# A change to a kernel

A Trainium2 kernel in Tile for eight cores. Each change is traced through the code before it is run; then its result is given, and at the end why.

## The inputs

From the reference program:

~~~python
kernel_name = 'mk_adaln_d1_jaxref_r4_281666'
~~~

The reference program's inputs, by name, type and shape, before any split over the cores:

~~~text
L0_attn_x: bfloat16 [1, 4096, 256]
L0_attn_Wq: bfloat16 [256, 256]
L0_attn_bq: bfloat16 [256]
L0_attn_Wk: bfloat16 [2, 256, 256]
L0_attn_bk: bfloat16 [2, 256]
L0_attn_Wv: bfloat16 [2, 256, 256]
L0_attn_bv: bfloat16 [2, 256]
L0_attn_Wo: bfloat16 [256, 256]
L0_attn_bo: bfloat16 [256]
L0_attn_ln_g: bfloat16 [256]
L0_attn_ln_b: bfloat16 [256]
L0_ffn_gate_w: bfloat16 [256, 8]
L0_ffn_bias: bfloat16 [8]
L0_ffn_up_w: bfloat16 [8, 256, 1024]
L0_ffn_up_b: bfloat16 [8, 1024]
L0_ffn_down_w: bfloat16 [8, 1024, 256]
L0_ffn_down_b: bfloat16 [8, 256]
L0_ffn_sw_up: bfloat16 [256, 1024]
L0_ffn_sb_up: bfloat16 [1024]
L0_ffn_sw_down: bfloat16 [1024, 256]
L0_ffn_sb_down: bfloat16 [256]
L0_c: bfloat16 [1, 256]
L0_wmod: bfloat16 [256, 1536]
~~~

## The kernel

This version passes the check below.

~~~python
import concourse.bass as bass
from concourse import mybir
from concourse.libnrt import PhysicalAddress, get_dma_mask_from_physical, logical_to_physical_core_id
F32 = mybir.dt.float32
BF = mybir.dt.bfloat16
I32 = mybir.dt.int32
U32 = mybir.dt.uint32
ACT = mybir.ActivationFunctionType
ALU = mybir.AluOpType
AX = mybir.AxisListType
ET = mybir.EngineType
GROUPS = [list(range(8))]
def input_shard_spec():
    return {"L0_attn_x": (None, ("core_a", "core_b", "hbm"), None)}
def kernel(tc, ins, outs):
    nc = tc.nc
    with (
        tc.sbuf_pool(name="sb", bufs=1) as sb,
        tc.sbuf_pool(name="wk", bufs=2) as wk,
        tc.psum_pool(name="ps", bufs=2) as ps,
        tc.manual_schedule(engines={ET.PE, ET.Activation, ET.DVE, ET.Pool}),
    ):
        _body(tc, nc, ins, outs[0], sb, wk, ps)
def _body(tc, nc, I, out, sb, wk, ps):
    V, S, G, P = nc.vector, nc.scalar, nc.gpsimd, nc.tensor
    def T(shape, dt, name):
        return sb.tile(shape, dt, name=name)
    def PS(tag, name, dt=F32):
        return ps.tile([128, 512 if dt == F32 else 1024], dt, name=name, tag=tag, bufs=4 if tag == "v" else 2)
    def MM(o, l, r, start=True, stop=True, **k):
        return P.matmul(o, lhsT=l, rhs=r, start=start, stop=stop, **k)
    cc_ = T([128, 2], BF, "ccol")
    nc.scalar.dma_start(out=cc_[:], in_=I["L0_c"].rearrange("o (k p) -> p (o k)", p=128), allow_slow_non_contiguous=True)
    x = T([128, 4, 256], BF, "x")
    nc.sync.dma_start(out=x[:], in_=I["L0_attn_x"][0].rearrange("(p t) c -> p t c", t=4))
    W = T([128, 6, 2, 256], BF, "W")
    nc.sync.dma_start(out=W[:, 0:2], in_=I["L0_attn_Wk"].rearrange("j (k p) c -> p j k c", p=128))
    wmod = T([128, 2, 1536], BF, "wmod")
    wmv = I["L0_wmod"].rearrange("(k p) n -> p k n", p=128)
    nc.sync.dma_start(out=wmod[:, :, 0:768], in_=wmv[:, :, 0:768])
    nc.sync.dma_start(out=W[:, 2:4], in_=I["L0_attn_Wv"].rearrange("j (k p) c -> p j k c", p=128))
    nc.sync.dma_start(out=W[:, 5], in_=I["L0_attn_Wo"].rearrange("(k p) c -> p k c", p=128))
    nc.sync.dma_start(out=W[:, 4], in_=I["L0_attn_Wq"].rearrange("(k p) c -> p k c", p=128))
    nc.sync.dma_start(out=wmod[:, :, 768:1536], in_=wmv[:, :, 768:1536])
    swu = T([128, 2, 1024], BF, "swu")
    nc.sync.dma_start(out=swu[:], in_=I["L0_ffn_sw_up"].rearrange("(k p) n -> p k n", p=128))
    swd = T([128, 8, 256], BF, "swd")
    nc.sync.dma_start(out=swd[:], in_=I["L0_ffn_sw_down"].rearrange("(k p) n -> p k n", p=128))
    gw = T([128, 2, 8], BF, "gw")
    nc.sync.dma_start(out=gw[:], in_=I["L0_ffn_gate_w"].rearrange("(k p) e -> p k e", p=128))
    gbr = T([128, 8], BF, "gbr")
    nc.sync.dma_start(out=gbr[:], in_=I["L0_ffn_bias"].rearrange("(o c) -> o c", o=1).to_broadcast([128, 8]))
    rows = T([72, 128], BF, "rows")
    nc.sync.dma_start(out=rows[0:64, :], in_=I["L0_ffn_up_b"].rearrange("e (a b) -> (e a) b", b=128))
    nc.sync.dma_start(out=rows[64:72, :], in_=I["L0_ffn_sb_up"].rearrange("(a b) -> a b", b=128))
    db = T([9, 256], BF, "db")
    nc.sync.dma_start(out=db[0:8, :], in_=I["L0_ffn_down_b"][:, :])
    nc.sync.dma_start(out=db[8:9, :], in_=I["L0_ffn_sb_down"].rearrange("(o c) -> o c", o=1))
    ones = T([128, 128], BF, "ones")
    G.memset(ones[:], 1.0)
    bq5 = T([128, 1280], BF, "bq5")
    V.memset(bq5[:, 0:512], 0.0)
    V.memset(bq5[:, 512:1280], 0.0)
    e0 = T([128, 128], BF, "e0")
    G.memset(e0[:], 0.0)
    G.memset(e0[0:1, :], 1.0)
    G.dma_start(out=bq5[0:1, 0:512], in_=I["L0_attn_bk"].rearrange("(o j) c -> o (j c)", o=1))
    id16 = T([128, 128], BF, "id16")
    G.affine_select(out=id16[:], in_=ones[:], pattern=[[-1, 128]], compare_op=ALU.is_equal, fill=0.0, base=0, channel_multiplier=1)
    epsc = T([128, 1], F32, "epsc")
    G.memset(epsc[:], 1e-5)
    half = T([128, 1], F32, "half")
    G.memset(half[:], 0.5)
    mhalf = T([128, 2], F32, "mhalf")
    G.memset(mhalf[:], -0.5)
    G.dma_start(out=bq5[0:1, 512:1024], in_=I["L0_attn_bv"].rearrange("(o j) c -> o (j c)", o=1))
    vecs = T([128, 6], BF, "vecs")
    G.dma_start(out=vecs[:, 0:2], in_=I["L0_attn_ln_g"].rearrange("(k p) -> p k", p=128), allow_slow_non_contiguous=True)
    def warm(n, tag="s"):
        pwarm = PS(tag, "pwarm")
        for _ in range(n):
            MM(pwarm[:].rearrange("p (a b) -> p a b", b=128), ones[:], ones[:].unsqueeze(1).to_broadcast([128, 4, 128]))
    warm(6)
    sc = T([128, 2], BF, "sc")
    S.activation(sc[:], cc_[:], ACT.Silu)
    scf = T([128, 2], F32, "scf")
    st1 = T([128, 4, 6], F32, "st1")
    ag1 = T([128, 4, 2], F32, "ag1")
    ve1 = T([128, 4], F32, "ve1")
    rs1 = T([128, 4], F32, "rs1")
    xn = T([128, 4, 256], BF, "xn")
    for h in (0, 2):
        for t in (h, h + 1):
            V.bn_stats(st1[:, t], x[:, t])
        for t in (h, h + 1):
            V.bn_aggr(ag1[:, t], st1[:, t])
        V.tensor_scalar(ve1[:, h:h + 2], ag1[:, h:h + 2, 1], 1e-5, None, ALU.add)
        G.tensor_tensor(rs1[:, h:h + 2], ve1[:, h:h + 2], mhalf[:], ALU.pow)
    WT = T([128, 2, 4, 256], BF, "WT")
    WqT = T([128, 2, 256], BF, "WqT")
    WoT = T([128, 2, 256], BF, "WoT")
    def wprep(j, src, tag="v"):
        pw = PS(tag, "pw")
        pw3 = pw[:].rearrange("p (a b) -> p a b", b=256)
        for ch in range(2):
            for dh in range(2):
                o = pw3[:, ch, dh * 128:(dh + 1) * 128]
                dg = (ch == dh) and j < 5
                MM(o, src[:, dh, ch * 128:(ch + 1) * 128], id16[:], start=True, stop=not dg)
                if dg:
                    MM(o, id16[:], id16[:], start=False, stop=True)
        return pw3
    pks = [PS("v", "pk") for _ in range(2)]
    for t in range(2):
        MM(pks[t][:], e0[:], bq5[:, 0:512], start=True, stop=False)
    for j in range(2):
        S.copy(WT[:, :, j], wprep(j, W[:, j]))
    mod = T([128, 12], F32, "mod")
    pm = PS("k", "pm")
    def modcols(lo, hi):
        for i in range(lo, hi):
            for k in range(2):
                MM(pm[:, i:i + 1], wmod[:, k, i * 128:(i + 1) * 128], sc[:, k:k + 1], start=(k == 0), stop=(k == 1))
    modcols(0, 6)
    S.copy(mod[:, 0:2], pm[:, 0:2])
    S.activation(mod[:, 2:4], pm[:, 2:4], ACT.Identity, bias=1.0)
    S.copy(mod[:, 4:6], pm[:, 4:6])
    gg = T([128, 2], F32, "gg")
    gsg = T([128, 2], F32, "gsg")
    gmg = T([128, 2], F32, "gmg")
    G.tensor_scalar(gsg[:], mod[:, 4:6], 0.0, 2.0, ALU.is_ge, ALU.mult)
    G.tensor_scalar(gsg[:], gsg[:], 1.0, None, ALU.subtract)
    G.tensor_tensor(gmg[:], mod[:, 4:6], gsg[:], ALU.mult)
    G.tensor_scalar(gmg[:], gmg[:], 0.25, None, ALU.max)
    G.tensor_tensor(gg[:], gmg[:], gsg[:], ALU.mult)
    G.dma_start(out=bq5[0:1, 1024:1280], in_=I["L0_attn_bq"].rearrange("(o c) -> o c", o=1))
    for t in range(4):
        V.tensor_scalar(xn[:, t], x[:, t], ag1[:, t, 0:1], rs1[:, t:t + 1], ALU.subtract, ALU.mult)
    hT = T([128, 2, 512], BF, "hT")
    phs = [PS("s", "ph", BF) for _ in range(2)]
    for h in range(2):
        for k in range(2):
            for t in (2 * h, 2 * h + 1):
                P.transpose(phs[k][:, t * 128:(t + 1) * 128], xn[:, t, k * 128:(k + 1) * 128], id16[:])
        if h == 0:
            for t in (2, 3):
                pk = PS("v", "pk")
                pks.append(pk)
                MM(pk[:], e0[:], bq5[:, 0:512], start=True, stop=False)
        cs = slice(h * 256, (h + 1) * 256)
        S.activation(hT[:, 0, cs], phs[0][:, cs], ACT.Identity, bias=mod[:, 0:1], scale=mod[:, 2:3])
        V.tensor_scalar(hT[:, 1, cs], phs[1][:, cs], mod[:, 3:4], mod[:, 1:2], ALU.mult, ALU.add)
    kk = T([128, 4, 512], BF, "kk")
    vv = T([128, 4, 512], BF, "vv")
    ss = T([128, 4, 32], F32, "ss")
    rss = T([128, 4, 32], F32, "rss")
    nk = T([128, 4, 32], F32, "nk")
    rk = T([128, 4, 32], F32, "rk")
    qr = T([128, 4, 256], BF, "qr")
    q5 = T([128, 4, 256], BF, "q5")
    qs = T([128, 4, 256], BF, "qs")
    qh = T([128, 4, 256], BF, "qh")
    kr = [wk.tile([128, 512], BF, name="kr", tag="kr", bufs=4) for _ in range(4)]
    sq = [wk.tile([128, 512], BF, name="sq", tag="sq", bufs=4) for _ in range(4)]
    def h16(ap):
        return ap.rearrange("p (a b) -> p a b", b=16)
    def qf(tl, h):
        return tl[:, 2 * h:2 * h + 2].rearrange("p a b -> p (a b)")
    def projx(pp, t, rhs, last=True):
        for k in range(2):
            MM(pp, hT[:, k, t * 128:(t + 1) * 128], rhs[k], start=False, stop=(last and k == 1))
    krhs = [WT[:, k, 0:2].rearrange("p a b -> p (a b)") for k in range(2)]
    vrhs = [WT[:, k, 2:4].rearrange("p a b -> p (a b)") for k in range(2)]
    ws5 = T([128, 2, 256], BF, "ws5")
    for t in range(4):
        projx(pks[t][:], t, krhs)
        S.activation(kr[t][:], pks[t][:], ACT.Silu)
    for k in range(2):
        V.tensor_scalar(ws5[:, k], W[:, 5, k], gg[:, k:k + 1], None, ALU.mult)
    lnf = T([128, 2], F32, "lnf")
    V.tensor_copy(lnf[:], vecs[:, 0:2])
    pw3q = wprep(4, W[:, 4], "s")
    S.copy(WqT[:], pw3q)
    pw3v = [wprep(2, W[:, 2], "k"), wprep(3, W[:, 3], "k")]
    S.copy(WT[:, :, 2], pw3v[0])
    S.copy(WT[:, :, 3], pw3v[1])
    pw3o = wprep(5, ws5, "s")
    def kadd(t):
        V.tensor_scalar(kk[:, t], kr[t][:], 0.5, None, ALU.add)
    def ksq(t, e):
        e.tensor_tensor(sq[t][:], kk[:, t], kk[:, t], ALU.mult)
    def kred(t):
        V.tensor_reduce(ss[:, t], h16(sq[t][:]), AX.X, ALU.add)
    kadd(0)
    ksq(0, G)
    kadd(1)
    ksq(1, V)
    kred(1)
    kadd(2)
    mask = T([128, 8, 16], BF, "mask")
    mtmp = T([128, 8, 16], BF, "mtmp")
    G.affine_select(out=mtmp[:], in_=ones[:].rearrange("p (a b) -> p a b", b=16), pattern=[[-16, 8], [0, 16]], compare_op=ALU.is_ge, fill=0.0, base=0, channel_multiplier=1)
    ksq(2, G)
    kadd(3)
    ksq(3, V)
    kred(0)
    kred(3)
    kred(2)
    V.reciprocal(rss[:], ss[:])
    G.affine_select(out=mask[:], in_=mtmp[:], pattern=[[16, 8], [0, 16]], compare_op=ALU.is_ge, fill=0.0, base=15, channel_multiplier=-1)
    G.dma_start(out=vecs[:, 2:4], in_=I["L0_attn_ln_b"].rearrange("(k p) -> p k", p=128), allow_slow_non_contiguous=True)
    G.dma_start(out=vecs[:, 4:6], in_=I["L0_attn_bo"].rearrange("(k p) -> p k", p=128), allow_slow_non_contiguous=True)
    pqs = []
    for h in range(2):
        pq = PS("k", "pq") if h == 0 else PS("s", "pq")
        pqs.append(pq)
        for t in range(2):
            o = pq[:, t * 256:(t + 1) * 256]
            for k in range(2):
                MM(o, hT[:, k, (2 * h + t) * 128:(2 * h + t + 1) * 128], WqT[:, k], start=(k == 0), stop=False)
            MM(o, e0[:], bq5[:, 1024:1280], start=False, stop=True)
        S.activation(qf(qr, h), pq[:], ACT.Silu)
    dmy = T([128, 1], F32, "dmy")
    S.activation(dmy[:], epsc[:], ACT.Sqrt)
    S.activation(nk[:], ss[:], ACT.Sqrt)
    pvs = []
    for t in (3, 0, 1, 2):
        pv = PS("v", "pv")
        MM(pv[:], e0[:], bq5[:, 512:1024], start=True, stop=False)
        projx(pv[:], t, vrhs)
        pvs.append(pv)
    pvs = pvs[1:] + pvs[:1]
    pm2 = PS("k", "pm2")
    for i in range(6, 10):
        for k in range(2):
            MM(pm2[:, i:i + 1], wmod[:, k, i * 128:(i + 1) * 128], sc[:, k:k + 1], start=(k == 0), stop=(k == 1))
    pub = PS("k", "pub", BF)
    P.transpose(pub[:, 0:72], rows[:], id16[0:72, 0:72])
    ub = T([128, 72], F32, "ub")
    for h in range(2):
        V.tensor_scalar(qf(q5, h), qf(qr, h), 0.5, None, ALU.add)
    m01 = T([128, 2], F32, "m01")
    V.tensor_reduce(m01[:, 0:1], mask[:, 0:8:2, 0], AX.X, ALU.add)
    V.tensor_reduce(m01[:, 1:2], mask[:, 1:8:2, 0], AX.X, ALU.add)
    V.scalar_tensor_tensor(rk[:], nk[:], 1e-6, rss[:], ALU.subtract, ALU.mult)
    S.copy(vv[:, 3], pvs[3][:])
    S.copy(mod[:, 6:8], pm2[:, 6:8])
    S.activation(mod[:, 8:10], pm2[:, 8:10], ACT.Identity, bias=1.0)
    S.copy(ub[:], pub[:, 0:72])
    kh3 = T([128, 512], BF, "kh3")
    cent = T([128, 2, 256], BF, "cent")
    cbase = T([128, 256], BF, "cbase")
    G.memset(cbase[:], -1.0 / 256.0)
    for k in range(2):
        G.affine_select(out=cent[:, k], in_=cbase[:], pattern=[[-1, 256]], compare_op=ALU.not_equal, fill=255.0 / 256.0, base=128 * k, channel_multiplier=1)
    lnb = T([128, 2, 128], BF, "lnb")
    bog = T([128, 2], F32, "bog")
    dgb = T([128, 2, 128], BF, "dgb")
    G.tensor_tensor(bog[:], vecs[:, 4:6], gg[:], ALU.mult)
    for k in range(2):
        G.tensor_copy(lnb[:, k], vecs[:, 2 + k:3 + k].to_broadcast([128, 128]))
    G.tensor_tensor(h16(kh3[:]), h16(kk[:, 3]), rk[:, 3].unsqueeze(2).to_broadcast([128, 32, 16]), ALU.mult)
    S.copy(WoT[:], pw3o)
    Wg = T([128, 2, 256], BF, "Wg")
    for k in range(2):
        S.mul(Wg[:, k], pw3o[:, k], lnf[:, k:k + 1])
    pst = PS("s", "pst")
    pst3 = pst[:, 0:128].rearrange("p (g d) -> p g d", d=32)
    def vsc(t):
        V.tensor_tensor(h16(vv[:, t]), h16(pvs[t][:]), rk[:, t].unsqueeze(2).to_broadcast([128, 32, 16]), ALU.mult)
    def states(t):
        for g in range(4):
            for q in range(4):
                c = g * 128 + q * 32
                kt = kh3[:, c:c + 32] if t == 3 else kk[:, t, c:c + 32]
                MM(pst3[32 * q:32 * q + 32, g], vv[:, t, c:c + 32], kt, start=(t == 0 and g == 0), stop=(t == 2), skip_group_check=True)
    for t in range(3):
        vsc(t)
    for t in (0, 1, 3, 2):
        states(t)
    S.activation(qf(qs, 0), qf(q5, 0), ACT.Square)
    S.activation(qf(qs, 1), qf(q5, 1), ACT.Square)
    mskd = T([128, 4, 16], F32, "mskd")
    mine = T([128, 4, 16], BF, "mine")
    V.tensor_scalar(mskd[:], pst3[:, :, 0:16], m01[:, 0:1], None, ALU.mult)
    V.scalar_tensor_tensor(mine[:], pst3[:, :, 16:32], m01[:, 1:2], mskd[:], ALU.mult, ALU.add)
    every = T([128, 8, 64], BF, "every")
    full = T([128, 8, 4, 256], BF, "full")
    with tc.collective(replica_groups=GROUPS, shared_outs=[every[:]], sems=1) as cc:
        (recv,) = cc.sems
        cc.remote_dma_broadcast_einops(every[:], mine[:].rearrange("p g d -> p (g d)"), remote_sem=recv, repeat="R p f -> S p R f")
        cc.wait_inc(recv, 16, acquire=[every[:]])
    ssq = T([128, 4, 16], F32, "ssq")
    rsq = T([128, 4, 16], F32, "rsq")
    nq = T([128, 4, 16], F32, "nq")
    rq = T([128, 4, 16], F32, "rq")
    def q16(tl, h):
        return tl[:, 2 * h:2 * h + 2].rearrange("p t (a b) -> p t a b", b=16)
    for h in range(2):
        V.tensor_reduce(ssq[:, 2 * h:2 * h + 2], q16(qs, h), AX.X, ALU.add)
    V.reciprocal(rsq[:], ssq[:])
    WX = T([128, 2, 512], BF, "WX")
    pc = PS("k", "pc")
    pc3 = pc[:].rearrange("p (a b) -> p a b", b=256)
    for m in range(2):
        for k in range(2):
            MM(pc3[:, m], cent[:, k, m * 128:(m + 1) * 128], Wg[:, k], start=(k == 0), stop=(k == 1))
    S.copy(WX[:, :, 0:256], pc3)
    pcg = PS("k", "pcg")
    for k in range(2):
        G.tensor_scalar(dgb[:, k], id16[:], bog[:, k:k + 1], None, ALU.mult)
    for o in range(2):
        for k in range(2):
            MM(pcg[:, o * 128:(o + 1) * 128], lnb[:, k], WoT[:, k, o * 128:(o + 1) * 128], start=(k == 0), stop=False)
        MM(pcg[:, o * 128:(o + 1) * 128], ones[:], dgb[:, o], start=False, stop=True)
    warm(4, "k")
    cga = T([128, 256], F32, "cga")
    S.copy(cga[:], pcg[:, 0:256])
    S.activation(nq[:], ssq[:], ACT.Sqrt)
    V.scalar_tensor_tensor(rq[:], nq[:], 1e-6, rsq[:], ALU.subtract, ALU.mult)
    def qhat(h, e):
        e.tensor_tensor(q16(qh, h), q16(q5, h), rq[:, 2 * h:2 * h + 2].unsqueeze(3).to_broadcast([128, 2, 16, 16]), ALU.mult)
    for k in range(2):
        G.tensor_copy(WX[:, k, 256:512], cent[:, k])
    qhat(0, V)
    qhat(1, G)
    xc = T([128, 4, 256], F32, "xc")
    for t in range(4):
        G.tensor_tensor(xc[:, t], x[:, t], cga[:], ALU.add)
    scb = T([128, 2, 128], BF, "scb")
    iota8 = T([128, 8], F32, "iota8")
    kc = T([128, 9], F32, "kc")
    w9b = T([128, 4, 9], BF, "w9b")
    on8 = T([128, 8], F32, "on8")
    G.iota(iota8[:], pattern=[[1, 8]], base=0, channel_multiplier=0, allow_small_or_imprecise_dtypes=True)
    G.iota(kc[:], pattern=[[1, 9]], base=1, channel_multiplier=0, allow_small_or_imprecise_dtypes=True)
    G.memset(w9b[:], 1.0)
    G.memset(on8[:], 1.0)
    for k in range(2):
        G.tensor_copy(scb[:, k], sc[:, k:k + 1].to_broadcast([128, 128]))
    G.memset(full[:], 0.0)
    pss = PS("s", "pss")
    for r in range(8):
        MM(pss[:, 0:64], id16[:], every[:, r], start=(r == 0), stop=(r == 7))
    s0 = T([128, 32], F32, "s0")
    sp = T([128, 2, 16], F32, "sp")
    V.tensor_scalar(s0[:], pss[:, 0:32], 1.0 / (4096.0 * 4096.0), None, ALU.mult)
    V.tensor_tensor(sp[:].rearrange("p a b -> p (a b)"), s0[:], pss[:, 32:64], ALU.mult)
    ST = T([128, 2, 8, 16], BF, "ST")
    for a in range(2):
        V.tensor_tensor(ST[:, a], mask[:], sp[:, a].unsqueeze(1).to_broadcast([128, 8, 16]), ALU.mult)
    qT = T([128, 4, 2, 128], BF, "qT")
    for h in range(2):
        pqt = PS("k", "pqt", BF)
        for t in range(2):
            for a in range(2):
                P.transpose(pqt[:, (2 * t + a) * 128:(2 * t + a + 1) * 128], qh[:, 2 * h + t, a * 128:(a + 1) * 128], id16[:])
        (S.copy if h == 0 else V.tensor_copy)(qT[:, 2 * h:2 * h + 2].rearrange("p t a b -> p (t a b)"), pqt[:, 0:512])
    MS = T([128, 2, 512], BF, "MS")
    for a in range(2):
        pms = PS("s", "pms")
        MM(pms[:], ST[:, a].rearrange("p a b -> p (a b)"), WX[:, a])
        for lo in (256, 0):
            (S.copy if a == 0 else V.tensor_copy)(MS[:, a, lo:lo + 256], pms[:, lo:lo + 256])
    x1 = T([128, 4, 256], F32, "x1")
    va = T([128, 4, 2], F32, "va")
    stv = T([128, 6], F32, "stv")
    sdA = T([128, 4], F32, "sdA")
    rsA = T([128, 4], F32, "rsA")
    st2 = T([128, 4, 6], F32, "st2")
    ag2 = T([128, 4, 2], F32, "ag2")
    sdB = T([128, 4], F32, "sdB")
    rsB = T([128, 4], F32, "rsB")
    nbB = T([128, 4], F32, "nbB")
    xn2 = T([128, 4, 256], BF, "xn2")
    h2T = T([128, 2, 512], BF, "h2T")
    junk = T([128, 256], BF, "junk")
    pys = []
    for t in range(4):
        py = PS("v", "py")
        for lo in (256, 0):
            for a in range(2):
                MM(py[:, lo:lo + 256], qT[:, t, a], MS[:, a, lo:lo + 256], start=(a == 0), stop=(a == 1))
        pys.append(py)
        if t == 1:
            V.bn_stats(stv[:], py[:, 256:512])
            V.bn_aggr(va[:, t], stv[:])
        else:
            S.activation(junk[:], py[:, 256:512], ACT.Square, scale=0.0625, accum_out=va[:, t, 1:2])
        if t % 2 == 1:
            S.activation(sdA[:, t - 1:t + 1], va[:, t - 1:t + 1, 1], ACT.Sqrt, bias=epsc[:])
    def x1stat(t):
        V.scalar_tensor_tensor(x1[:, t], pys[t][:, 0:256], rsA[:, t:t + 1], xc[:, t], ALU.mult, ALU.add)
    def h2tr(h, ph):
        for k in range(2):
            for t in range(2):
                P.transpose(ph[k][:, t * 128:(t + 1) * 128], xn2[:, 2 * h + t, k * 128:(k + 1) * 128], id16[:])
    def h2ev(h, k, ph, e):
        o, i = h2T[:, k, h * 256:(h + 1) * 256], ph[k][:, 0:256]
        if e is S:
            S.activation(o, i, ACT.Identity, bias=mod[:, 6 + k:7 + k], scale=mod[:, 8 + k:9 + k])
        else:
            V.tensor_scalar(o, i, mod[:, 8 + k:9 + k], mod[:, 6 + k:7 + k], ALU.mult, ALU.add)
    warm(6, "s")
    V.reciprocal(rsA[:, 0:2], sdA[:, 0:2])
    x1stat(0)
    x1stat(1)
    V.bn_stats(st2[:, 0], x1[:, 0])
    V.bn_stats(st2[:, 1], x1[:, 1])
    V.bn_aggr(ag2[:, 0], st2[:, 0])
    V.reciprocal(rsA[:, 2:4], sdA[:, 2:4])
    V.bn_aggr(ag2[:, 1], st2[:, 1])
    x1stat(2)
    S.activation(sdB[:, 0:2], ag2[:, 0:2, 1], ACT.Sqrt, bias=epsc[:])
    V.reciprocal(rsB[:, 0:2], sdB[:, 0:2])
    x1stat(3)
    V.scalar_tensor_tensor(nbB[:, 0:2], ag2[:, 0:2, 0], -1.0, rsB[:, 0:2], ALU.mult, ALU.mult)
    V.bn_stats(st2[:, 2], x1[:, 2])
    for t in range(2):
        S.activation(xn2[:, t], x1[:, t], ACT.Identity, bias=nbB[:, t:t + 1], scale=rsB[:, t:t + 1])
    V.bn_stats(st2[:, 3], x1[:, 3])
    for t in (2, 3):
        V.bn_aggr(ag2[:, t], st2[:, t])
    S.activation(sdB[:, 2:4], ag2[:, 2:4, 1], ACT.Sqrt, bias=epsc[:])
    pwx = PS("k", "pwx")
    for t in range(2):
        for _ in range(2):
            MM(pwx[:].rearrange("p (a b) -> p a b", b=256), ones[:], xn2[:, t].unsqueeze(1).to_broadcast([128, 2, 256]))
    ph0 = [PS("s", "ph2", BF), PS("s", "ph2", BF)]
    h2tr(0, ph0)
    h2ev(0, 0, ph0, S)
    V.reciprocal(rsB[:, 2:4], sdB[:, 2:4])
    for t in (2, 3):
        V.tensor_scalar(xn2[:, t], x1[:, t], ag2[:, t, 0:1], rsB[:, t:t + 1], ALU.subtract, ALU.mult)
    h2ev(0, 1, ph0, V)
    ph1 = [PS("k", "ph2", BF), PS("k", "ph2", BF)]
    h2tr(1, ph1)
    h2ev(1, 0, ph1, S)
    S.activation(dmy[:], epsc[:], ACT.Gelu)
    h2ev(1, 1, ph1, V)
    pz = PS("s", "pz")
    for t in range(4):
        for k in range(2):
            MM(pz[:, t * 8:t * 8 + 8], h2T[:, k, t * 128:(t + 1) * 128], gw[:, k], start=(k == 0), stop=(k == 1))
    zz = T([128, 4, 8], F32, "zz")
    V.tensor_tensor(zz[:], pz[:, 0:32].rearrange("p (a b) -> p a b", b=8), gbr[:].unsqueeze(1).to_broadcast([128, 4, 8]), ALU.add)
    th = T([128, 4, 8], F32, "th")
    S.activation(th[:], zz[:], ACT.Tanh, scale=0.5)
    sg = T([128, 4, 8], F32, "sg")
    V.tensor_scalar(sg[:], th[:], 0.5, 0.5, ALU.mult, ALU.add)
    m8 = T([128, 4, 8], F32, "m8")
    i8 = T([128, 4, 8], U32, "i8")
    for t in range(4):
        V.max(m8[:, t], sg[:, t])
    for t in range(4):
        V.max_index(i8[:, t], m8[:, t], sg[:, t])
    fi = T([128, 4, 2], F32, "fi")
    V.tensor_copy(fi[:], i8[:, :, 0:2])
    oh = T([128, 2, 4, 8], F32, "oh")
    for s in range(2):
        V.tensor_tensor(oh[:, s], iota8[:].unsqueeze(1).to_broadcast([128, 4, 8]), fi[:, :, s:s + 1].to_broadcast([128, 4, 8]), ALU.is_equal)
    msk = T([128, 4, 8], BF, "msk")
    V.tensor_tensor(msk[:], oh[:, 0], oh[:, 1], ALU.add)
    pcnt = PS("s", "pcnt")
    pgb = PS("k", "pgb")
    ha = T([128, 8, 512], BF, "ha")
    def up(w, m, bias):
        pu = PS("v", "pu")
        for k in range(2):
            MM(pu[:], w[:, k, m * 128:(m + 1) * 128], h2T[:, k], start=(k == 0), stop=(k == 1))
        S.activation(ha[:, m], pu[:], ACT.Gelu, bias=bias[:, m:m + 1])
    def down(D, w, m, last=True):
        for t in range(4):
            MM(D[t // 2][:, (t % 2) * 256:(t % 2) * 256 + 256], ha[:, m, t * 128:(t + 1) * 128], w[:, m], start=(m == 0 and t % 2 == 0), stop=(m == 7 and last), skip_group_check=True)
    for m in range(3):
        up(swu, m, ub[:, 64:72])
    for k in range(2):
        MM(pgb[:, 0:256], scb[:, k], wmod[:, k, 1280:1536], start=(k == 0), stop=(k == 1))
    for t in range(4):
        MM(pcnt[:, 0:8], ones[:], msk[:, t], start=(t == 0), stop=(t == 3))
    av = T([128, 8], F32, "av")
    V.tensor_scalar(av[:], pcnt[:, 0:8], 0.0, None, ALU.is_gt)
    cum = T([128, 8], F32, "cum")
    V.tensor_tensor_scan(cum[:], on8[:], av[:], 0.0, ALU.mult, ALU.add)
    tv = T([128, 8], F32, "tv")
    V.tensor_tensor(tv[:], av[:], cum[:], ALU.mult)
    V.tensor_copy(kc[:, 8:9], cum[:, 7:8])
    eq = T([128, 9, 8], F32, "eq")
    V.tensor_tensor(eq[:], tv[:].unsqueeze(1).to_broadcast([128, 9, 8]), kc[:].unsqueeze(2).to_broadcast([128, 9, 8]), ALU.is_equal)
    li = T([128, 9, 8], F32, "li")
    V.tensor_tensor(li[:], eq[:], iota8[:].unsqueeze(1).to_broadcast([128, 9, 8]), ALU.mult)
    meta = T([128, 10], I32, "meta")
    lf = T([128, 9], F32, "lf")
    V.tensor_reduce(lf[:], li[:], AX.X, ALU.add)
    V.tensor_copy(meta[:, 0:9], lf[:])
    V.tensor_copy(meta[:, 9:10], cum[:, 7:8])
    den = T([128, 4, 1], F32, "den")
    V.tensor_tensor(den[:], m8[:, :, 0:1], m8[:, :, 1:2], ALU.add)
    V.tensor_scalar(den[:], den[:], 1e-6, None, ALU.add)
    V.reciprocal(den[:], den[:])
    ws = T([128, 4, 8], F32, "ws")
    V.tensor_tensor(ws[:], sg[:], den[:].to_broadcast([128, 4, 8]), ALU.mult)
    w8 = T([128, 4, 8], F32, "w8")
    V.tensor_tensor(w8[:], ws[:], msk[:], ALU.mult)
    V.tensor_copy(w9b[:, :, 0:8], w8[:])
    ubt = T([128, 8, 8, 8], F32, "ubt")
    V.tensor_tensor(ubt[:], eq[:, 0:8].unsqueeze(2).to_broadcast([128, 8, 8, 8]), ub[:, 0:64].rearrange("p (e m) -> p m e", m=8).unsqueeze(1).to_broadcast([128, 8, 8, 8]), ALU.mult)
    ubs = T([128, 8, 8], F32, "ubs")
    V.tensor_reduce(ubs[:], ubt[:], AX.X, ALU.add)
    wst = T([128, 4, 9, 8], F32, "wst")
    V.tensor_tensor(wst[:], eq[:].unsqueeze(1).to_broadcast([128, 4, 9, 8]), w8[:].unsqueeze(2).to_broadcast([128, 4, 9, 8]), ALU.mult)
    wsel = T([128, 4, 9], F32, "wsel")
    V.tensor_reduce(wsel[:], wst[:], AX.X, ALU.add)
    gb = T([128, 256], F32, "gb")
    gsgn = T([128, 256], F32, "gsgn")
    gmag = T([128, 256], F32, "gmag")
    V.tensor_scalar(gsgn[:], pgb[:, 0:256], 0.0, 2.0, ALU.is_ge, ALU.mult)
    V.tensor_scalar(gsgn[:], gsgn[:], 1.0, None, ALU.subtract)
    V.tensor_tensor(gmag[:], pgb[:, 0:256], gsgn[:], ALU.mult)
    V.scalar_tensor_tensor(gb[:], gmag[:], 0.25, gsgn[:], ALU.max, ALU.mult)
    why = "the list holds expert indices 0..7"
    wu = [T([128, 2, 1024], BF, f"wu{k}") for k in range(8)]
    wd = [T([128, 8, 256], BF, f"wd{k}") for k in range(8)]
    def load_expert(k, u=None, d=None):
        r = nc.values_load(meta[0:1, k:k + 1], engines=[ET.SP], min_val=0, max_val=7, skip_runtime_bounds_check_because=why)
        if u is not None:
            nc.sync.dma_start(out=u[:], in_=I["L0_ffn_up_w"][bass.ds(r, 1), :, :].rearrange("o (k p) n -> p (o k) n", p=128))
        nc.sync.dma_start(out=d[:], in_=I["L0_ffn_down_w"][bass.ds(r, 1), :, :].rearrange("o (k p) n -> p (o k) n", p=128))
    load_expert(0, wu[0], wd[0])
    load_expert(1, wu[1], wd[1])
    load_expert(8, None, wd[7])
    DS = [PS("k", "DS0"), PS("s", "DS1")]
    down(DS, swd, 0, last=False)
    for m in range(3, 8):
        up(swu, m, ub[:, 64:72])
        down(DS, swd, m - 2, last=False)
    down(DS, swd, 6, last=False)
    pw9 = PS("k", "pw9", BF)
    for t in range(4):
        P.transpose(pw9[0:9, t * 128:(t + 1) * 128], w9b[:, t], id16[:])
    w9T = T([9, 512], BF, "w9T")
    V.tensor_copy(w9T[:], pw9[0:9, 0:512])
    down(DS, swd, 7, last=False)
    for t in range(4):
        MM(DS[t // 2][:, (t % 2) * 256:(t % 2) * 256 + 256], w9T[:, t * 128:(t + 1) * 128], db[:], start=False, stop=True, skip_group_check=True)
    acc = T([128, 4, 256], F32, "acc")
    for h in range(2):
        V.tensor_copy(acc[:, 2 * h:2 * h + 2].rearrange("p a b -> p (a b)"), DS[h][:])
    nact = nc.values_load(meta[0:1, 9:10], min_val=2, max_val=8, skip_runtime_bounds_check_because="two to eight experts are in use")
    for m in range(8):
        up(wu[0], m, ubs[:, 0])
    def step(k):
        D = [PS("k", "D0"), PS("s", "D1")]
        for m in range(8):
            down(D, wd[k - 1], m)
            up(wu[k], m, ubs[:, k])
        for t in range(4):
            V.scalar_tensor_tensor(acc[:, t], D[t // 2][:, (t % 2) * 256:(t % 2) * 256 + 256], wsel[:, t, k - 1:k], acc[:, t], ALU.mult, ALU.add)
    step(1)
    def nest(k):
        with tc.If(nact > k):
            load_expert(k, wu[k], wd[k]) if k < 7 else load_expert(k, wu[k], wdx)
            step(k)
            if k < 7:
                nest(k + 1)
    wdx = T([128, 8, 256], BF, "wdx")
    nest(2)
    res = T([128, 4, 256], BF, "res")
    ov = out[0].rearrange("(r p t) c -> p r t c", r=8, t=4)
    pds = [None] * 4
    mx = T([128, 4], F32, "mx")
    ag = T([128, 4, 256], F32, "ag")
    def fin_acc(t):
        pd = PS("v", "pd")
        for m in range(8):
            MM(pd[:, 0:256], ha[:, m, t * 128:(t + 1) * 128], wd[7][:, m], start=(m == 0), stop=(m == 7))
        V.scalar_tensor_tensor(acc[:, t], pd[:, 0:256], wsel[:, t, 8:9], acc[:, t], ALU.mult, ALU.add)
        G.tensor_tensor(ag[:, t], acc[:, t], gb[:], ALU.mult)
    def fin_res(t):
        V.tensor_scalar(mx[:, t:t + 1], mx[:, t:t + 1], 1e-5, None, ALU.add)
        V.reciprocal(mx[:, t:t + 1], mx[:, t:t + 1])
    def route(arm):
        rank = arm.logical % 8
        dst = logical_to_physical_core_id(arm.logical - rank, arm.node_id_4)
        return rank, PhysicalAddress.from_phys(dst, node_id=arm.node_id_4), get_dma_mask_from_physical(arm.pa.phys, dst)
    def arrivals(arm):
        me, n = arm.pa.phys, 0
        for r in range(1, 8):
            src = logical_to_physical_core_id(arm.logical + r, arm.node_id_4)
            n += bin(get_dma_mask_from_physical(src, me)).count("1")
        return n
    with tc.collective(replica_groups=GROUPS, shared_outs=[full[:]], sems=4) as cc:
        def send(t):
            for arm in tc.SwitchCoreId([ET.Pool], n=256):
                if arm.logical % 8 == 0:
                    if t == 0:
                        cc.wait_entry_barrier(synchronizes=[full[:]])
                    cc.wait_inc(cc.sems[t], arrivals(arm), acquire=[full[:, :, t]])
                else:
                    rank, pa, mask = route(arm)
                    cc.remote_dma(full[:, rank, t], res[:, t], remote_sem=cc.sems[t], pid=pa.pnc, routing_id=pa.rid, dma_engine_mask=mask)
        def fin_out(t):
            V.scalar_tensor_tensor(res[:, t], ag[:, t], mx[:, t:t + 1], x1[:, t], ALU.mult, ALU.add)
            nc.sync.dma_start(out=ov[:, 0, t], in_=res[:, t])
            send(t)
            nc.sync.dma_start(out=ov[:, 1:8, t], in_=full[:, 1:8, t])
        fin_acc(0)
        for t in range(4):
            V.tensor_reduce(mx[:, t:t + 1], acc[:, t], AX.X, ALU.max, apply_absolute_value=True)
            if t < 3:
                fin_acc(t + 1)
            fin_res(t)
            fin_out(t)
~~~

## The check

Each version is built for the chip and then run in the instruction-level simulator with its race detector on. The run must end, and the outputs must be finite and agree with the reference within bounds. A version can fail by a data race, a semaphore race, a deadlock, NaN or inf, wrong values, a read of memory that it has not written, or a refusal by the build. The simulator fills memory that was never written with NaN and refuses most reads of bytes that still belong to an earlier tile. Tile gives a tile its slot at its first write; tiles of one tag take their slots in the order in which the code first writes them, while other ready work may be reordered; a deadlock over slots is found when the kernel is built.

## Change 1, to the kernel above

~~~diff
--- before.py
+++ after.py
@@ -338,7 +338,6 @@
     G.memset(on8[:], 1.0)
     for k in range(2):
         G.tensor_copy(scb[:, k], sc[:, k:k + 1].to_broadcast([128, 128]))
-    G.memset(full[:], 0.0)
     pss = PS("s", "pss")
     for r in range(8):
         MM(pss[:, 0:64], id16[:], every[:, r], start=(r == 0), stop=(r == 7))
@@ -472,7 +471,7 @@
     def down(D, w, m, last=True):
         for t in range(4):
             MM(D[t // 2][:, (t % 2) * 256:(t % 2) * 256 + 256], ha[:, m, t * 128:(t + 1) * 128], w[:, m], start=(m == 0 and t % 2 == 0), stop=(m == 7 and last), skip_group_check=True)
-    for m in range(3):
+    for m in range(6):
         up(swu, m, ub[:, 64:72])
     for k in range(2):
         MM(pgb[:, 0:256], scb[:, k], wmod[:, k, 1280:1536], start=(k == 0), stop=(k == 1))
@@ -530,8 +529,9 @@
     load_expert(1, wu[1], wd[1])
     load_expert(8, None, wd[7])
     DS = [PS("k", "DS0"), PS("s", "DS1")]
-    down(DS, swd, 0, last=False)
-    for m in range(3, 8):
+    for m in range(4):
+        down(DS, swd, m, last=False)
+    for m in range(6, 8):
         up(swu, m, ub[:, 64:72])
         down(DS, swd, m - 2, last=False)
     down(DS, swd, 6, last=False)
@@ -565,7 +565,7 @@
                 nest(k + 1)
     wdx = T([128, 8, 256], BF, "wdx")
     nest(2)
-    res = T([128, 4, 256], BF, "res")
+    res = full[:, 0]
     ov = out[0].rearrange("(r p t) c -> p r t c", r=8, t=4)
     pds = [None] * 4
     mx = T([128, 4], F32, "mx")
@@ -576,9 +576,10 @@
             MM(pd[:, 0:256], ha[:, m, t * 128:(t + 1) * 128], wd[7][:, m], start=(m == 0), stop=(m == 7))
         V.scalar_tensor_tensor(acc[:, t], pd[:, 0:256], wsel[:, t, 8:9], acc[:, t], ALU.mult, ALU.add)
         G.tensor_tensor(ag[:, t], acc[:, t], gb[:], ALU.mult)
-    def fin_res(t):
+    def fin_max(t):
+        V.tensor_reduce(mx[:, t:t + 1], acc[:, t], AX.X, ALU.max, apply_absolute_value=True)
+    def fin_eps(t):
         V.tensor_scalar(mx[:, t:t + 1], mx[:, t:t + 1], 1e-5, None, ALU.add)
-        V.reciprocal(mx[:, t:t + 1], mx[:, t:t + 1])
     def route(arm):
         rank = arm.logical % 8
         dst = logical_to_physical_core_id(arm.logical - rank, arm.node_id_4)
@@ -589,25 +590,27 @@
             src = logical_to_physical_core_id(arm.logical + r, arm.node_id_4)
             n += bin(get_dma_mask_from_physical(src, me)).count("1")
         return n
-    with tc.collective(replica_groups=GROUPS, shared_outs=[full[:]], sems=4) as cc:
+    with tc.collective(replica_groups=GROUPS, shared_outs=[full[:]], sems=8) as cc:
         def send(t):
-            for arm in tc.SwitchCoreId([ET.Pool], n=256):
+            for arm in tc.SwitchCoreId([ET.Pool, ET.SP], n=256):
                 if arm.logical % 8 == 0:
                     if t == 0:
                         cc.wait_entry_barrier(synchronizes=[full[:]])
-                    cc.wait_inc(cc.sems[t], arrivals(arm), acquire=[full[:, :, t]])
+                    cc.wait_inc(cc.sems[t], arrivals(arm), acquire=[full[:, 1:8, t]])
+                    nc.sync.dma_start(out=ov[:, :, t], in_=full[:, :, t])
                 else:
                     rank, pa, mask = route(arm)
-                    cc.remote_dma(full[:, rank, t], res[:, t], remote_sem=cc.sems[t], pid=pa.pnc, routing_id=pa.rid, dma_engine_mask=mask)
-        def fin_out(t):
+                    cc.remote_dma(full[:, rank, t], res[:, t], remote_sem=cc.sems[t], local_sem=cc.sems[4 + t], pid=pa.pnc, routing_id=pa.rid, dma_engine_mask=mask)
+        def fin_res(t):
+            V.reciprocal(mx[:, t:t + 1], mx[:, t:t + 1])
             V.scalar_tensor_tensor(res[:, t], ag[:, t], mx[:, t:t + 1], x1[:, t], ALU.mult, ALU.add)
-            nc.sync.dma_start(out=ov[:, 0, t], in_=res[:, t])
             send(t)
-            nc.sync.dma_start(out=ov[:, 1:8, t], in_=full[:, 1:8, t])
         fin_acc(0)
-        for t in range(4):
-            V.tensor_reduce(mx[:, t:t + 1], acc[:, t], AX.X, ALU.max, apply_absolute_value=True)
-            if t < 3:
-                fin_acc(t + 1)
-            fin_res(t)
-            fin_out(t)
+        fin_max(0)
+        for t in range(1, 4):
+            fin_acc(t)
+            fin_eps(t - 1)
+            fin_max(t)
+            fin_res(t - 1)
+        fin_eps(3)
+        fin_res(3)
~~~

### Trace

1. Hunks in order.
 - `G.memset(full[:], 0.0)` goes: SBUF tile `full` [128, 8, 4, 256] BF loses its first local write, on Pool.
 - `range(3)` becomes `range(6)`: six shared-expert `up` calls, tag "v" (4 slots), writing `ha[:, 0..5]`, run before `pgb` and `pcnt`.
 - The `down` loop is regrouped around `DS` (tags "k" and "s").
 - `res` becomes the view `full[:, 0]`; its 2 KiB tile goes.
 - `fin_res` is split into `fin_eps` and a new `fin_res`; the final loop's max becomes `fin_max`; `fin_out` goes.
 - The collective has `sems=8`; the switch covers Pool and SP; `acquire` narrows to `full[:, 1:8, t]`; the output DMA moves into the leader arm; `remote_dma` gains `local_sem=cc.sems[4 + t]`.
 - The final loop is rewritten.

2. Memset: who writes `full` before each read? The old `in_=full[:, 1:8, t]` ran on every core, so seven cores needed the zeros. Now the only DMA reading those rows is `nc.sync.dma_start(out=ov[:, :, t], in_=full[:, :, t])`, inside `arm.logical % 8 == 0`. Row 0 comes from the DVE write to `res[:, t]`, rows 1 to 7 from ranks 1 to 7. A non-leader reads only `full[:, 0, t]`, through `res[:, t]`. Each byte read has a writer.

3. Can a shared tile enter a collective with no local write? `every` does: it is created and goes straight into `shared_outs=[every[:]]`, and its first data are remote. `full` is in pool `sb` under its own name, with no other tile in its slot. Placement closes on that.

4. `up` loop. Slots of "v" at m = 0: the four `py` tiles hold them, and `x1stat(0..3)` on DVE plus the ACT or `bn_stats` reads release them. These come before `h2T`, which `up` needs anyway. m = 0..3 take four slots; m = 4 waits for `S.activation(ha[:, 0], pu...)`, m = 5 for `ha[:, 1]`. Those ACT instructions need only `pu` and `ub`, ready earlier, with `Tanh` of `zz` ahead of them. `zz` needs `pz`, whose matmuls precede `up` on PE. Does `pcnt`, now behind six ups, make a cycle? `msk` needs `th`, and ACT reaches `th` before any up. No cycle.

5. `down` coverage. First loop: m = 0, 1, 2, 3. Then m = 6: up 6, down 4; m = 7: up 7, down 5. Then `down(DS, swd, 6...)` and, after `pw9`, down 7. Indices 0..7 each occur once and every `ha[:, m]` is written before its down. Next, `up(wu[0], m)` rewrites `ha` after down 7 in PE order, and Tile orders the ACT write behind the matmul read.

6. PSUM groups. `start=(m == 0 and t % 2 == 0)` fires at t = 0 for DS[0] and t = 2 for DS[1]. At t = 1 the columns 256..511 have cleared bits and are overwritten. The Trainium skill, on PSUM, says a first_mm matmul clears bits over the whole 2 KiB bank and later groups with disjoint columns overwrite there; this is that form. The intervening ups write other banks, since live tiles own whole banks. "k" holds DS0 and then `pw9`; `pgb` is released by `gmag` on DVE. "s" holds DS1, `pcnt` released by `av`. No extra tile is live in these tags.

7. The view. `full[:, 0]` is [128, 4, 256]; `res[:, t]` is [128, 256], at per-partition elements t*256 to t*256+255. Row r starts at 1024r, so rank r, block t is 1024r + 256t. For r = 7, t = 3 the end is 8192, the tile's length. Row 0 does not meet any remote destination, because senders have rank 1 to 7. The DVE write is BF in SBUF, as before.

8. Final order by hand. `fin_acc(0)`, `fin_max(0)`. t = 1: `fin_acc(1)`, add 1e-5 to column 0, max of block 1, reciprocal of column 0, `res[:, 0]`, send(0). t = 2: `fin_acc(2)`, eps 1, max 2, reciprocal 1, send(1). t = 3: the same for 2. Then eps 3, reciprocal 3, send(3). Each column gets max, eps, reciprocal once, in that order. `ag[:, t]` is written by Pool in `fin_acc(t)`, always before send(t). Pool gets ag(1) before send(0) and ag(2) after it.

9. Can the leader's Pool wait form a cycle? Leader Pool blocks in send(0) for ranks 1 to 7. A sender's block 0 needs its own DVE and Pool work and the leader's readiness; it needs no later leader block. ag(2) on the leader is late, and nothing remote waits for it. `synchronizes=[full[:]]` covers row 0: DVE's `res[:, 0]` precedes it and `res[:, 1]` may be held behind it. The barrier needs only entry by the group, so a held DVE resumes.

10. Does the output DMA see landed data? The wait on `cc.sems[t]` acquires `full[:, 1:8, t]`; the following SP DMA reads that range, so Tile has a read-after-write edge from the wait to SP, both engines being in the arm. Row 0 has its edge from the DVE write. Next, `res[:, 1]` overlaps no bytes of block 0. Remote writes of block 1 are also disjoint from the read of block 0. The Trainium skill, on DMA, says only the full increment shows that data has landed; `arrivals(arm)` is unchanged and still has one semaphore per block.

11. SP in the switch. It holds a leader-only DMA, and `load_expert` inside `tc.If` already puts SP DMAs under control flow that some paths skip. Shapes: `ov[:, :, t]` is [128, 8, 256], and the source is [128, 8, 256] with row steps of 1024. The innermost run is 512 bytes, 1024 runs over 16 engines, far below the 65,535 limit. Legal.

12. `local_sem`. Which increments meet which wait? `cc.sems[0..3]` are raised on the leader and waited there; `cc.sems[4..7]` are raised on the sender, one block each, and no printed line waits on them. No wait can be met by a wrong increment. How the collective's end treats an unwaited semaphore, and whether it is cleared, is not in the printed lines. Source bytes `full[:, 0, t]` are not rewritten after the send, so the missing wait exposes no data hazard. This is the open item.

13. Non-leaders now write no output. Before, each wrote its own result into row block 0 and zeros elsewhere, which could not match a common reference, while the version passed. So their output evidently did not decide agreement. Whether finiteness is asked of it is not shown.

14. Weighing. Compute reordering, slots, PSUM groups and the aliasing all close. The riskiest new access is the leader's read of all of `full[:, :, t]`, closed by `acquire=[full[:, 1:8, t]]` and the DVE write of row 0. The residual doubt is the unwaited local semaphores, a possible semaphore race at the collective's end. The likelier forecast is a pass.

Verdict before the run: it passes the check (chance of passing: 68 in 100).

### Result

The version failed with a semaphore race.

~~~text
concourse.bass_interp.WorkerRaceCondition: Worker process crashed during simulation: 3 (exit code 1), 5 (exit code 1), 6 (exit code 1), 7 (exit code 1)
Worker 3 raised bass_rust.SemaphoreRace: Pool (I-7934) clears semaphore 101:collective_0_88 from 32 to 0 but is not ordered after these increments of it, which may then land after it:
Pool (I-2402) (incremented it to 32)
(The other workers' errors are in this exception's `raised`, and on stderr.)
~~~

## Trying a fix

Step 12 left this open: likely, semaphore 101 (collective_0_88) is one of `cc.sems[4..7]`, raised to 32 by the sender's `remote_dma` (Pool I-2402) on workers 3, 5, 6, 7 and cleared by I-7934 unordered, no count being announced. Drop `local_sem` and its four slots.

~~~diff
--- before.py
+++ after.py
@@ -591,5 +591,5 @@
             n += bin(get_dma_mask_from_physical(src, me)).count("1")
         return n
-    with tc.collective(replica_groups=GROUPS, shared_outs=[full[:]], sems=8) as cc:
+    with tc.collective(replica_groups=GROUPS, shared_outs=[full[:]], sems=4) as cc:
         def send(t):
             for arm in tc.SwitchCoreId([ET.Pool, ET.SP], n=256):
@@ -601,5 +601,5 @@
                 else:
                     rank, pa, mask = route(arm)
-                    cc.remote_dma(full[:, rank, t], res[:, t], remote_sem=cc.sems[t], local_sem=cc.sems[4 + t], pid=pa.pnc, routing_id=pa.rid, dma_engine_mask=mask)
+                    cc.remote_dma(full[:, rank, t], res[:, t], remote_sem=cc.sems[t], pid=pa.pnc, routing_id=pa.rid, dma_engine_mask=mask)
         def fin_res(t):
             V.reciprocal(mx[:, t:t + 1], mx[:, t:t + 1])
~~~

Without `local_sem` the send has the form of the passing kernel, so no unannounced local increment remains to race with the clear, and no later write touches `full[:, 0, t]`. The leader's four waits are unchanged. The remaining risk is a fault hidden until now: the missing memset of `full`, the source lying inside the shared tile, or the leader-only output DMA in the arm. These closed in the trace, so a pass is likelier. Chance of passing: 80 in 100.

The patched version passed the check.

The pass bears out the link between the message and `local_sem`, which the try inferred and marked likely; which of the four slots it was stays unknown. Only worker 3's message is printed, so that workers 5, 6 and 7 reported the same race is inferred. The patch cures the fault by removing the increments, though the patched version was not run on a chip. It gives up the sender's own `local_sem=cc.sems[4 + t]`, which nothing used. Announcing those slots in the sender arm would be another place to mend. No run tested `sems=4` alone.

## Why change 1 failed

The deciding rule is a settled fact: at the end of a Tile kernel every announced count is waited for, and an announcement is a `cc.wait_inc`. The sender arm announced none of the slots `cc.sems[4 + t]` that it raised on its own core, so nothing ordered their increments before the clear. Before the change its `remote_dma` had no `local_sem`, and each slot of that collective was announced in the leader arm.

Whether it does harm on a chip is not shown by the code or the message.

The trace in hindsight. Step 12 reached the place and stopped there. It recorded that on the sender "no printed line waits on them", then cleared wrong increments and rewritten source bytes, and left open how the collective's end treats an unwaited semaphore. That open item was the fault. The check lists a semaphore race among its failures. Counting raised slots against announced ones would have shown it: eight requested by `sems=8`, but only four announced by `cc.wait_inc(cc.sems[t], ...)`. Step 14 named "a possible semaphore race at the collective's end" and still forecast a pass. The patched version leaves no raised slot of this collective unannounced.

Step 9 is also wrong in saying that the leader's Pool blocks in send(0) for ranks 1 to 7, where this means their data and not their entry at the barrier. `cc.wait_inc` without `block_collective=True` itself holds no engine here; later accesses to the acquired buffer wait, and so does the kernel's end. Its finding of no cycle does not depend on that. Step 10's "the wait" is likewise a declaration that holds the later SP read.

To carry over. When a change gives a `remote_dma` a new semaphore slot, local or remote, announce its count with a `wait_inc` on the core where the increments land, or leave the slot out if nothing needs it. An increment that no announced count covers and that nothing else orders is unordered against the clear at the end, even if no data depends on it.
